# A change to a kernel

A Trainium2 kernel in Tile for eight cores. Each change is traced through the code before it is run; then its result is given, and at the end why.

## The inputs

From the reference program:

~~~python
kernel_name = 'mk_decoder_postln_d1_seqx_r4_f30bfd'
~~~

The reference program's inputs, by name, type and shape, before any split over the cores:

~~~text
x: bfloat16 [4, 512, 256]
ctx_1024: bfloat16 [4, 64, 256]
L0_attn_w_q: bfloat16 [256, 256]
L0_attn_w_k: bfloat16 [256, 256]
L0_attn_w_v: bfloat16 [256, 256]
L0_attn_w_o: bfloat16 [256, 256]
L0_xattn_wq: bfloat16 [256, 256]
L0_xattn_bq: bfloat16 [256]
L0_xattn_wk: bfloat16 [256, 256]
L0_xattn_bk: bfloat16 [256]
L0_xattn_wv: bfloat16 [256, 256]
L0_xattn_bv: bfloat16 [256]
L0_xattn_wo: bfloat16 [256, 256]
L0_xattn_bo: bfloat16 [256]
L0_ffn_router_w: bfloat16 [8, 256]
L0_ffn_w1: bfloat16 [8, 1024, 256]
L0_ffn_w2: bfloat16 [8, 256, 1024]
~~~

## The kernel

This version passes the check below.

~~~python
import concourse.bass as bass
import concourse.tile as tile
from concourse import mybir
from concourse.libnrt import PhysicalAddress, fabric_of
from concourse.masks import make_identity
BF = mybir.dt.bfloat16
F32 = mybir.dt.float32
I32 = mybir.dt.int32
ALU = mybir.AluOpType
ACT = mybir.ActivationFunctionType
AX = mybir.AxisListType
ET = mybir.EngineType
EIGHT = ("core_a", "core_b", "hbm")
FOUR = ("core_a", "core_b")
def input_shard_spec():
    return {
        "x": (FOUR, None, None),
        "ctx_1024": (FOUR, None, None),
        "L0_ffn_w1": (EIGHT, None, None),
        "L0_ffn_w2": (EIGHT, None, None),
    }
def kernel(tc, ins, outs):
    nc = tc.nc
    out = outs[0]
    x, ctx = ins["x"], ins["ctx_1024"]
    half = nc.sync.partition_id() % 2
    V, A, G, PE = nc.vector, nc.scalar, nc.gpsimd, nc.tensor
    ALONE = 4
    with tc.tile_pool(name="w", bufs=1) as W, tc.tile_pool(name="s", bufs=2) as S, tc.tile_pool(name="e", bufs=12) as E, \
            tc.tile_pool(name="h", bufs=6) as H, tc.tile_pool(name="p", bufs=1, space=bass.MemoryType.PSUM) as P:
        def psS():
            return P.tile([128, 1024], F32, name="ps_s", tag="s", bufs=2)
        def psM(dt=F32):
            return P.tile([128, 512 if dt == F32 else 1024], dt, name="ps_m", tag="m", bufs=2)
        def psO(dt=F32):
            return P.tile([128, 512 if dt == F32 else 1024], dt, name="ps_o", tag="o", bufs=1)
        def psA():
            return P.tile([128, 512], F32, name="ps_a", tag="a", bufs=1)
        def psL(dt=F32):
            return P.tile([128, 1024 if dt == F32 else 2048], dt, name="ps_l", tag="s", bufs=2)
        xin = W.tile([128, 4, 256], BF, name="xin")
        xown = W.tile([128, 2, 256], BF, name="xown")
        sw = W.tile([128, 4, 2, 256], BF, name="sw")
        xw = W.tile([128, 4, 2, 256], BF, name="xw")
        w1n = W.tile([128, 8, 256], BF, name="w1n")
        w2n = W.tile([128, 2, 1024], BF, name="w2n")
        ctxn = W.tile([64, 256], BF, name="ctxn")
        rwn = W.tile([8, 256], BF, name="rwn")
        bqk = W.tile([128, 2, 2], BF, name="bqk")
        bv = W.tile([1, 256], BF, name="bv")
        bo = W.tile([1, 256], BF, name="bo")
        def ldw(eng, dst, i, n):
            eng.dma_start(out=dst[:, i], in_=ins[n].rearrange("(c p) d -> p c d", p=128))
        ldw(A, sw, 1, "L0_attn_w_k")
        ldw(A, sw, 0, "L0_attn_w_q")
        for i in range(2):
            nc.sync.dma_start(out=xin[:, 2 * i:2 * i + 2, :], in_=x[0, 256 * i:256 * i + 256, :].rearrange("(c p) d -> p c d", p=128))
        A.preload_act_table_set("natural_log_exp_and_others")
        A.dma_start(out=w1n[:], in_=ins["L0_ffn_w1"][0].rearrange("(c p) d -> p c d", p=128))
        nc.sync.dma_start(out=w2n[:], in_=ins["L0_ffn_w2"][0].rearrange("(c p) d -> p c d", p=128))
        ldw(nc.sync, sw, 2, "L0_attn_w_v")
        ldw(nc.sync, sw, 3, "L0_attn_w_o")
        nc.sync.dma_start(out=xown[:], in_=x[0, bass.ds(half * 256, 256), :].rearrange("(c p) d -> p c d", p=128))
        nc.sync.dma_start(out=ctxn[:], in_=ctx[0])
        for i, n in ((1, "k"), (2, "v"), (0, "q"), (3, "o")):
            nc.sync.dma_start(out=xw[:, i], in_=ins["L0_xattn_w" + n].rearrange("(c p) d -> p c d", p=128))
        for i, n in enumerate(("q", "k")):
            nc.sync.dma_start(out=bqk[:, i], in_=ins["L0_xattn_b" + n].rearrange("(c p) -> p c", p=128))
        nc.sync.dma_start(out=bv[:], in_=ins["L0_xattn_bv"].rearrange("(o d) -> o d", o=1))
        nc.sync.dma_start(out=bo[:], in_=ins["L0_xattn_bo"].rearrange("(o d) -> o d", o=1))
        nc.sync.dma_start(out=rwn[:], in_=ins["L0_ffn_router_w"][:, :])
        kc = W.tile([1, 6], I32, name="kc")
        for i, v in enumerate((1, 128, 2, 8, 4, 256)):
            V.memset(kc[:, i:i + 1], v)
        junk = W.tile([128, 512], BF, name="junk")
        V.memset(junk[:], 0.0)
        def warm(ps, n, lhsT, rhs):
            for _ in range(n):
                PE.matmul(ps, lhsT, rhs, start=True, stop=True)
        ident = W.tile([128, 128], BF, name="ident")
        make_identity(nc, ident[:])
        pi = W.tile([128, 1], I32, name="pi")
        G.iota(pi[:], pattern=[[0, 1]], base=0, channel_multiplier=1)
        cg = W.tile([128, 8], F32, name="cg")
        G.iota(cg[:], pattern=[[1, 8]], base=0, channel_multiplier=0, allow_small_or_imprecise_dtypes=True)
        pg = W.tile([128, 1], I32, name="pg")
        V.tensor_scalar(pg[:], pi[:], 4, None, op0=ALU.logical_shift_right)
        pgf = W.tile([128, 1], F32, name="pgf")
        V.tensor_copy(pgf[:], pg[:])
        rowm = W.tile([128, 8], F32, name="rowm")
        V.tensor_scalar(rowm[:], cg[:], pgf[:], None, op0=ALU.is_equal)
        par1 = W.tile([128, 1], I32, name="par1")
        V.tensor_scalar(par1[:], pg[:], 1, None, op0=ALU.bitwise_and)
        msk = W.tile([128, 2], F32, name="msk")
        V.tensor_copy(msk[:, 1:2], par1[:])
        V.tensor_scalar(msk[:, 0:1], par1[:], -1.0, 1.0, op0=ALU.mult, op1=ALU.add)
        shift = W.tile([128, 1], F32, name="shift")
        G.memset(shift[:], -76.0)
        nhalf = W.tile([128, 1], F32, name="nhalf")
        G.memset(nhalf[:], -0.5)
        epst = W.tile([128, 1], F32, name="epst")
        G.memset(epst[:], 1e-5)
        va = W.tile([128, 4, 16, 17], BF, name="va")
        G.memset(va[:, :, :, 16:17], 1.0)
        ones = W.tile([128, 128], BF, name="ones")
        G.memset(ones[:], 1.0)
        v2b = W.tile([128, 8, 2, 17], BF, name="v2b")
        G.memset(v2b[:], 0.0)
        G.memset(v2b[0:64, :, 0, 16:17], 1.0)
        G.memset(v2b[64:128, :, 1, 16:17], 1.0)
        ebase = W.tile([128, 8], F32, name="ebase")
        G.memset(ebase[:], 2.718281828459045)
        tri = W.tile([128, 128], F32, name="tri")
        G.iota(tri[:], pattern=[[1, 128]], base=0, channel_multiplier=-1, allow_small_or_imprecise_dtypes=True)
        ups = W.tile([128, 128], BF, name="ups")
        G.tensor_scalar(ups[:], tri[:], 0.0, None, op0=ALU.is_gt)
        iof = W.tile([128, 128], F32, name="iof")
        G.iota(iof[:], pattern=[[1, 128]], base=1, channel_multiplier=0, allow_small_or_imprecise_dtypes=True)
        io1 = W.tile([128, 128], BF, name="io1")
        G.tensor_copy(io1[:], iof[:])
        NY = 3
        ySs = [W.tile([128, 4, 128], BF, name=f"yS{i}") for i in range(NY)]
        for i in range(NY):
            G.memset(ySs[i][:], 0.0)
        xT = W.tile([128, 2, 512], BF, name="xT")
        swT = W.tile([128, 4, 2, 256], BF, name="swT")
        kT = W.tile([128, 2, 2, 512], BF, name="kT")
        qs = W.tile([128, 2, 256], BF, name="qs")
        qz = W.tile([128, 2, 4, 256], BF, name="qz")
        V.memset(qz[:, 0].rearrange("p a b -> p (a b)"), 0.0)
        G.memset(qz[:, 1].rearrange("p a b -> p (a b)"), 0.0)
        rec = W.tile([128, 4, 16], F32, name="rec")
        ctxT = W.tile([128, 2, 128], BF, name="ctxT")
        rwT = W.tile([128, 2, 8], BF, name="rwT")
        k2T = W.tile([128, 2, 64], BF, name="k2T")
        k2b = W.tile([128, 2, 8, 64], BF, name="k2b")
        bqf = W.tile([128, 2, 2], F32, name="bqf")
        x2 = W.tile([128, 2, 256], BF, name="x2")
        Pm = W.tile([128, 2, 8, 128], BF, name="Pm")
        ws = W.tile([128, 2, 8], F32, name="ws")
        GT = W.tile([128, 2, 8, 128], BF, name="GT")
        xg = W.tile([128, 8, 4, 128], BF, name="xg")
        wown = [W.tile([128, 2048], BF, name=f"wown{i}") for i in range(2)]
        wall = [W.tile([128, 8, 2048], BF, name=f"wall{i}") for i in range(2)]
        res = W.tile([128, 2, 256], BF, name="res")
        rall = [W.tile([128, 8, 256], BF, name=f"rall{t}") for t in range(2)]
        def transposes(ps, srcs, w=128):
            for i, s in enumerate(srcs):
                p = s.shape[0]
                PE.transpose(ps[:s.shape[1], i * w:i * w + p], s, ident[:p, :p])
        def swtr(i, copy):
            ps = psM(BF)
            transposes(ps, [sw[:, i, t, c * 128:(c + 1) * 128] for c in range(2) for t in range(2)])
            copy(swT[:, i].rearrange("p c d -> p (c d)"), ps[:, 0:512])
        def xtr(i, copy):
            ps = psL(BF)
            transposes(ps, [xin[:, 2 * i + t, c * 128:(c + 1) * 128] for c in range(2) for t in range(2)])
            copy(xT[:, :, i * 256:i * 256 + 256], ps[:, 0:512].rearrange("p (c q) -> p c q", c=2))
        pqs = {}
        def qproj(c):
            pqs[c] = pq = psO()
            for k in range(2):
                PE.matmul(pq[:, 0:256], swT[:, 0, k, c * 128:(c + 1) * 128], xT[:, k, bass.ds(qoff, 256)], start=k == 0, stop=k == 1)
            if c == 0:
                for j in range(2):
                    r = slice(32 * j, 32 * j + 32)
                    V.tensor_copy(qz[r, c, j, 0:128], pq[r, 0:128])
            V.tensor_copy(qs[:, c, :], pq[:, 0:256])
            for j in (2, 3) if c == 0 else range(4):
                r = slice(32 * j, 32 * j + 32)
                V.tensor_copy(qz[r, c, j, :], qs[r, c, :])
        def kproj(c):
            pk = psM()
            for k in range(2):
                PE.matmul(pk[:], swT[:, 1, k, c * 128:(c + 1) * 128], xT[:, k, :], start=k == 0, stop=k == 1)
            for par in range(2):
                if c:
                    V.tensor_scalar(kT[:, c, par, :], pk[:], msk[:, par:par + 1], None, op0=ALU.mult)
                else:
                    A.activation(kT[:, c, par, :], pk[:], ACT.Copy, scale=msk[:, par:par + 1])
        def qrest():
            for j in range(2):
                r = slice(32 * j, 32 * j + 32)
                V.tensor_copy(qz[r, 0, j, 128:256], qs[r, 0, 128:256])
        es = {}
        pos_ = {}
        def scores(i):
            t, c, par, jj = i >> 3, (i >> 2) & 1, (i >> 1) & 1, i & 1
            ps = psS()
            for kt in range(4):
                PE.matmul(ps[:, kt * 256:kt * 256 + 256].rearrange("p (j q) -> p j q", j=2), kT[:, c, par, kt * 128:(kt + 1) * 128],
                          qz[:, c, 2 * jj:2 * jj + 2, t * 128:(t + 1) * 128], start=True, stop=True)
            e = E.tile([128, 4, 2, 128], BF, name="e")
            A.activation(e[:].rearrange("p a b c -> p (a b c)"), ps[:], ACT.Exp, scale=0.25, bias=shift[:])
            es[i] = e
        def norm(po, a, t, kind, h0, n):
            v = po.rearrange("p (h d) -> p h d", d=17)
            r = rec[:, kind * 2 + t, h0:h0 + n]
            V.reciprocal(r, v[:, :, 16])
            V.tensor_tensor(a.rearrange("p (h d) -> p h d", d=16), v[:, :, 0:16], r.unsqueeze(2).to_broadcast([128, n, 16]), op=ALU.mult)
        at = [S.tile([128, 256], BF, name="at") for _ in range(2)]
        aT = [S.tile([128, 2, 128], BF, name="aT") for _ in range(2)]
        def av(i):
            t, c, par, jj = i >> 3, (i >> 2) & 1, (i >> 1) & 1, i & 1
            if i % 4 == 0:
                pos_[t, c] = psA()
            po = pos_[t, c]
            for j2 in range(2):
                h = 4 * jj + 2 * j2 + par
                for kt in range(4):
                    PE.matmul(po[:, h * 17:h * 17 + 17], es[i][:, kt, j2, :], va[:, kt, c * 8 + h, :], start=kt == 0, stop=kt == 3)
            if i % 4 == 3:
                norm(po[:, 0:136], at[t][:, c * 128:(c + 1) * 128], t, 0, c * 8, 8)
        def avT(t, c):
            pt = psO(BF)
            transposes(pt, [at[t][:, c * 128:(c + 1) * 128]])
            V.tensor_copy(aT[t][:, c, :], pt[:, 0:128])
        def ln(src, dst, on_act):
            for _ in ln_parts(src, dst, on_act):
                pass
        def ln_parts(src, dst, on_act, act_applies=False):
            st = S.tile([128, 6], F32, name="ln_st")
            V.bn_stats(st[:], src)
            mv = S.tile([128, 2], F32, name="ln_mv")
            V.bn_aggr(mv[:], st[:])
            rs = S.tile([128, 1], F32, name="ln_rs")
            if on_act:
                A.activation(rs[:], mv[:, 1:2], ACT.Ln, bias=epst[:])
                A.activation(rs[:], rs[:], ACT.Exp, scale=-0.5)
            else:
                V.tensor_scalar(rs[:], mv[:, 1:2], 1e-5, None, op0=ALU.add)
                G.tensor_tensor(rs[:], rs[:], nhalf[:], op=ALU.pow)
            yield
            if act_applies:
                nb = S.tile([128, 1], F32, name="ln_nb")
                V.tensor_scalar(nb[:], mv[:, 0:1], rs[:], -1.0, op0=ALU.mult, op1=ALU.mult)
                A.activation(dst, src, ACT.Identity, scale=rs[:], bias=nb[:])
            else:
                V.tensor_scalar(dst, src, mv[:, 0:1], rs[:], op0=ALU.subtract, op1=ALU.mult)
        def gates(t, pe):
            zs = S.tile([128, 1], F32, name="zs")
            wr = S.tile([128, 8], BF, name="wr")
            V.tensor_reduce(zs[:], pe[:], axis=AX.X, op=ALU.add)
            V.reciprocal(zs[:], zs[:])
            V.tensor_scalar(wr[:], pe[:], zs[:], None, op0=ALU.mult)
            yield
            pw = psO() if t else psM()
            for e in range(8):
                PE.matmul(pw[:, e:e + 1], Pm[:, t, e, :], wr[:, e:e + 1], start=True, stop=True)
            if t and om:
                pf = pw[0:1, 8:9]
                PE.matmul(pf, om.pop()[:], ones[:, 0:1], start=True, stop=True)
                V.tensor_scalar(bad[:], pf, 127.5, None, op0=ALU.is_lt)
            V.tensor_copy(ws[:, t, :], pw[:, 0:8])
            yield
            for g in range(0, 8, 4 if t else 8):
                es = range(g, g + (4 if t else 8))
                pt = psO(BF) if t else psL(BF)
                transposes(pt, [Pm[:, t, e, :] for e in es])
                gt = GT[:, t, g:es[-1] + 1].rearrange("p a b -> p (a b)")
                V.tensor_copy(gt[:, 0:512], pt[:, 0:512])
                if not t:
                    A.copy(gt[:, 512:1024], pt[:, 512:1024])
                yield
        def chain(t, slow=False):
            pool = psL if t else psM
            late = psO if t else psM
            ps = pool()
            PE.matmul(ps[:, 0:256], ident[:], xown[:, t, :], start=True, stop=False)
            for k in range(2):
                PE.matmul(ps[:, 0:256], aT[t][:, k, :], swT[:, 3, k, :], start=False, stop=k == 1)
            x1 = S.tile([128, 256], BF, name="x1")
            seen[t] = aT[t][:, 1, :]
            yield from ln_parts(ps[:, 0:256], x1[:], slow)
            yield
            pt = pool(BF)
            transposes(pt, [x1[:, 0:128], x1[:, 128:256]])
            x1T = S.tile([128, 2, 128], BF, name="x1T")
            V.tensor_copy(x1T[:].rearrange("p a b -> p (a b)"), pt[:, 0:256])
            seen[t] = x1[:, 0:128]
            yield
            pq = pool()
            for c in range(2):
                for k in range(2):
                    PE.matmul(pq[:, c * 128:c * 128 + 128], xw[:, 0, k, c * 128:(c + 1) * 128], x1T[:, k, :], start=k == 0, stop=k == 1)
            q2T = S.tile([128, 2, 128], BF, name="q2T")
            e2 = S.tile([128, 8, 128], BF, name="e2")
            e2s[t] = e2
            seen[t] = x1T[:, 1, :]
            for c in range(2):
                V.tensor_scalar(q2T[:, c, :], pq[:, c * 128:c * 128 + 128], bqf[:, 0, c:c + 1], None, op0=ALU.add)
            yield
            for c in range(2):
                px = pool()
                if slow:
                    PE.matmul(px[:, 0:512], q2T[:, c, :], k2b[:, c].rearrange("p a b -> p (a b)"), start=True, stop=True)
                    pxv = px[:, 0:512].rearrange("p (h k) -> p h k", h=8)
                    mx = S.tile([128, 8], F32, name="mx")
                    V.tensor_reduce(mx[:], pxv, axis=AX.X, op=ALU.max)
                    d = S.tile([128, 8, 64], F32, name="d", bufs=1)
                    V.tensor_tensor(d[:], pxv, mx[:].unsqueeze(2).to_broadcast([128, 8, 64]), op=ALU.subtract)
                    ex = S.tile([128, 512], BF, name="ex", bufs=1)
                    A.activation(ex[:], d[:].rearrange("p a b -> p (a b)"), ACT.Exp, scale=0.25)
                    px = psO(BF)
                    transposes(px, [ex[:, j * 128:(j + 1) * 128] for j in range(4)])
                    V.tensor_copy(e2[:, c * 4:c * 4 + 4, :].rearrange("p a b -> p (a b)"), px[:, 0:512])
                    continue
                for j in range(4):
                    PE.matmul(px[:, j * 128:j * 128 + 128], k2b[:, c, 2 * j:2 * j + 2, :].rearrange("p a b -> p (a b)"), q2T[:, c, :], start=True, stop=True)
                A.activation(e2[:, c * 4:c * 4 + 4, :].rearrange("p a b -> p (a b)"), px[:, 0:512], ACT.Exp, scale=0.25)
            yield
            po = late()
            for cj in range(8):
                PE.matmul(po[:, cj * 34:cj * 34 + 34], e2[:, cj, :], v2b[:, cj].rearrange("p a b -> p (a b)"), start=True, stop=True)
            seen[t] = e2[:, 7, :]
            a2 = S.tile([128, 256], BF, name="a2")
            norm(po[:, 0:272], a2[:], t, 1, 0, 16)
            yield
            pt = late(BF)
            transposes(pt, [a2[:, 0:128], a2[:, 128:256]])
            a2T = S.tile([128, 2, 128], BF, name="a2T")
            V.tensor_copy(a2T[:].rearrange("p a b -> p (a b)"), pt[:, 0:256])
            seen[t] = a2[:, 0:128]
            yield
            ps = late()
            PE.matmul(ps[:, 0:256], ident[:], x1[:], start=True, stop=False)
            PE.matmul(ps[:, 0:256], ones[0:1, :], bo[:], start=False, stop=False)
            for k in range(2):
                PE.matmul(ps[:, 0:256], a2T[:, k, :], xw[:, 3, k, :], start=False, stop=k == 1)
            seen[t] = a2T[:, 1, :]
            yield from ln_parts(ps[:, 0:256], x2[:, t, :], slow)
            yield
            pt = late(BF)
            transposes(pt, [x2[:, t, 0:128], x2[:, t, 128:256]])
            x2T = S.tile([128, 2, 128], BF, name="x2T")
            V.tensor_copy(x2T[:].rearrange("p a b -> p (a b)"), pt[:, 0:256])
            seen[t] = x2[:, t, 0:128]
            yield
            pr = late()
            for k in range(2):
                PE.matmul(pr[:, 0:8], x2T[:, k, :], rwT[:, k, :], start=k == 0, stop=k == 1)
            seen[t] = x2T[:, 1, :]
            lg = S.tile([128, 8], F32, name="lg")
            V.tensor_copy(lg[:], pr[:, 0:8])
            m8 = S.tile([128, 8], F32, name="m8")
            V.max(m8[:], lg[:])
            cnt = S.tile([128, 8], BF, name="cnt")
            V.tensor_scalar(cnt[:], lg[:], m8[:, 1:2], None, op0=ALU.is_ge)
            pe = S.tile([128, 8], F32, name="pe")
            V.tensor_scalar(pe[:], lg[:], m8[:, 0:1], None, op0=ALU.subtract)
            if slow or t == 0:
                A.activation(pe[:], pe[:], ACT.Exp)
                pes[t] = pe
            else:
                G.tensor_tensor(pe[:], ebase[:], pe[:], op=ALU.pow)
            gate[t] = gates(t, pe)
            yield
            pc = late()
            PE.matmul(pc[:, 0:8], ups[:], cnt[:], start=True, stop=True)
            PE.matmul(pc[:, 8:16], ones[:], cnt[:], start=True, stop=True)
            if t:
                V.tensor_tensor(nreg[1][:], pc[0:1, 8:16], c0[:], op=ALU.max)
            else:
                V.tensor_scalar(nreg[0][:], pc[0:1, 8:8 + ALONE], 1.0, None, op0=ALU.max)
                V.tensor_scalar(c0[:, ALONE:], pc[0:1, 8 + ALONE:16], 1.0, None, op0=ALU.max)
            pos = S.tile([128, 8], F32, name="pos")
            V.scalar_tensor_tensor(pos[:], pc[:, 0:8], 1.0, cnt[:], op0=ALU.add, op1=ALU.mult)
            place = lambda e: V.tensor_scalar(Pm[:, t, e, :], io1[:], pos[:, e:e + 1], None, op0=ALU.is_equal)
            order = [*range(ALONE, 8), *range(ALONE)] if t else range(8)
            for e in order[:2]:
                place(e)
            yield
            if t:
                shapes(t)
                yield
            for i, e in enumerate(order):
                if t == 0 and i == 2:
                    shapes(0)
                    yield
                    place(2)
                    place(3)
                    yield
                elif t == 0 and i == 4:
                    for f in order[4:]:
                        place(f)
                    yield
                elif t and i < 3:
                    place(order[2 * i + 2])
                    place(order[2 * i + 3])
                pd = (late if i < 6 else psM)()
                for k in range(2):
                    w = 128 if e < ALONE else 256
                    PE.matmul(pd[:, k * w:k * w + 128], x2[:, t, k * 128:(k + 1) * 128], Pm[:, t, e, :], start=k == 0, stop=True, skip_group_check=True)
                src = pd[:, 0:2 * w].rearrange("p (k s) -> p k s", k=2)[:, :, 0:128]
                if e < ALONE:
                    dst = xg[:, e, 2 * t:2 * t + 2, :]
                    if t:
                        dst, src = dst.shape_from_register(DR[e]), src.shape_from_register(DR[e])
                else:
                    dst = xg[:, e].rearrange("p (k t) s -> p k t s", k=2)[:, :, t]
                    if t:
                        dst, src = dst.shape_from_register(DR[e]), src.shape_from_register(DR[e])
                (V.tensor_copy if t else A.copy)(dst, src)
                yield
        gate, SR, DR, e2s, pes, seen, hots = {}, {}, {}, {}, {}, {}, []
        zb = W.tile([128, 1], F32, name="zb")
        zj = W.tile([128, 1], F32, name="zj")
        def shapes(t):
            why = "a tile has 128 tokens"
            for et, eng in ((ET.DVE, V), (ET.PE, PE), (ET.Activation, A)):
                one, big, two, eight, four, wide = KC[et]
                _, ns = nc.values_load_multi_w_load_instructions(nreg[t][:], engines=[et], min_val=0, max_val=128, skip_runtime_bounds_check_because=why)
                def regs(first, es, dim):
                    r = [eng.shape_register(first + i) for i in range(len(es))]
                    for g in range(0, len(es), 4):
                        eng.move_shape(r[g:g + 4], [[(one, ns[e]), dim, (one, one), (one, one)] for e in es[g:g + 4]])
                    return dict(zip(es, r))
                alone = {ET.DVE: (big, two), ET.PE: (one, one), ET.Activation: (big, eight)}[et]
                both = {ET.DVE: (big, four), ET.PE: (big, two), ET.Activation: (big, eight)}[et]
                SR[et, t] = regs(4 * t, range(ALONE), alone)
                if t:
                    if et == ET.DVE:
                        DR.update(SR[et, t])
                        DR.update(regs(12, range(ALONE, 8), (wide, two)))
                    SR[et, 2] = regs(8, range(ALONE, 8), both)
        KC = {}
        def consts():
            for et in (ET.PE, ET.Activation, ET.DVE):
                KC[et] = nc.values_load_multi_w_load_instructions(kc[0:1, :], engines=[et], min_val=1, max_val=256, skip_runtime_bounds_check_because="constants")[1]
        c0 = W.tile([1, 8], F32, name="c0")
        G.memset(c0[:], 1.0)
        nreg = [W.tile([1, n], I32, name=f"nreg{n}") for n in (ALONE, 8)]
        def flipw(j, src, copy=V.tensor_copy):
            ps = psO(BF)
            transposes(ps, src)
            copy(wown[j // 2][:, j % 2 * 1024:(j % 2 + 1) * 1024], ps[:])
        def xprep():
            ps = psM(BF)
            for c in range(2):
                PE.transpose(ps[:, c * 64:c * 64 + 64], ctxn[:, c * 128:(c + 1) * 128], ident[0:64, 0:64])
                PE.transpose(ps[:, 128 + c * 8:136 + c * 8], rwn[:, c * 128:(c + 1) * 128], ident[0:8, 0:8])
            V.tensor_copy(ctxT[:].rearrange("p a (r b) -> p a r b", r=2), ps[:, 0:128].rearrange("p (a b) -> p a b", a=2).unsqueeze(2).to_broadcast([128, 2, 2, 64]))
            V.tensor_copy(rwT[:].rearrange("p a b -> p (a b)"), ps[:, 128:144])
            G.tensor_copy(bqf[:], bqk[:])
            yield
            ps = psM()
            for c in range(2):
                for k in range(2):
                    PE.matmul(ps[:, c * 64:c * 64 + 64], xw[:, 1, k, c * 128:(c + 1) * 128], ctxT[:, k, 0:64], start=k == 0, stop=k == 1)
            for c in range(2):
                V.tensor_scalar(k2T[:, c, :], ps[:, c * 64:c * 64 + 64], bqf[:, 1, c:c + 1], None, op0=ALU.add)
                G.tensor_tensor(k2b[:, c], k2T[:, c, :].unsqueeze(1).to_broadcast([128, 8, 64]), rowm[:].unsqueeze(2).to_broadcast([128, 8, 64]), op=ALU.mult)
            yield
            ps = psO()
            for k in range(2):
                PE.matmul(ps[:, 0:256], ctxT[:, k, :], xw[:, 2, k, :], start=k == 0, stop=False)
            PE.matmul(ps[:, 0:256], ones[0:1, 0:128], bv[:], start=False, stop=True)
            for r in range(2):
                o = ps[r * 64:r * 64 + 64, 0:256]
                pv = o.rearrange("p (s r d) -> p s r d", s=8, r=2)
                V.tensor_copy(v2b[r * 64:r * 64 + 64, :, r, 0:16], pv[:, :, r, :])
            yield
        def vprep():
            swtr(2, V.tensor_copy)
            yield
            for g in range(2):
                ps = psM()
                for i in range(2):
                    kt = 2 * g + i
                    for k in range(2):
                        PE.matmul(ps[:, i * 256:i * 256 + 256], xT[:, k, kt * 128:(kt + 1) * 128], swT[:, 2, k, :], start=k == 0, stop=k == 1)
                V.tensor_copy(va[:, 2 * g:2 * g + 2, :, 0:16], ps[:].rearrange("p (t h d) -> p t h d", t=2, d=16))
                yield
        def bcast(i):
            with tc.collective(replica_groups=[list(range(8))], shared_outs=[wall[i][:]], sems=1, stream=f"w{i}") as cc:
                (recv,) = cc.sems
                inc = cc.remote_dma_broadcast_einops(wall[i][:], wown[i][:], remote_sem=recv, repeat="R p f -> S p R f")
                cc.wait_inc(recv, inc, acquire=[wall[i][:]])
        step = lambda g, n=1: [next(g, None) for _ in range(n)]
        w1s = [[w1n[:, t, j * 128:(j + 1) * 128] for t in range(8)] for j in range(2)]
        w2s = [[w2n[:, c, h * 128:(h + 1) * 128] for h in range(j * 4, j * 4 + 4) for c in range(2)] for j in range(2)]
        vp, xp, ch = vprep(), xprep(), [chain(0), chain(1)]
        def hot(n, cols=128):
            if not hots:
                hots.append(psA())
            warm(hots[0][:, 0:cols], n, seen[1], junk[:, 0:cols])
        w1T = wall[0][:].rearrange("p e (k h) -> p e k h", k=2)
        w2T = wall[1][:].rearrange("p e (h d) -> p e h d", h=8)
        hts, yvs, acc, om = {}, {}, [], []
        bad = W.tile([1, 1], I32, name="bad")
        def check_sums():
            ok = S.tile([128, 64], F32, name="ok")
            rv = rec[:].rearrange("p a b -> p (a b)")
            V.tensor_scalar(ok[:], rv, 1e-36, None, op0=ALU.is_ge)
            V.scalar_tensor_tensor(ok[:], rv, 1e33, ok[:], op0=ALU.is_le, op1=ALU.mult)
            om = S.tile([128, 1], BF, name="om")
            V.tensor_reduce(om[:], ok[:], axis=AX.X, op=ALU.min)
            return om
        def zero():
            V.scalar_tensor_tensor(zb[:], e2s[1][:, 7, 0:1], 0.0, pes[0][:, 0:1], op0=ALU.mult, op1=ALU.mult)
            A.activation(zj[:], zb[:], ACT.Gelu)
        def up(u):
            t, e = u
            rp, ra = SR[ET.PE, t][e], SR[ET.Activation, t][e]
            for hq in range(2 if t == 2 else 1):
                ph = psS()
                if t == 2:
                    phv = ph[:].rearrange("p (i t s) -> p i t s", i=4, t=2)
                    rhs = [xg[:, e, 2 * k:2 * k + 2, :] for k in range(2)]
                else:
                    phv = ph[:].rearrange("p (i s) -> p i s", i=8)
                    rhs = [xg[:, e, 2 * t + k, :] for k in range(2)]
                for i in range(phv.shape[1]):
                    hc = hq * 4 + i
                    for k in range(2):
                        PE.matmul(phv[:, i].shape_from_register(rp), w1T[:, e, k, hc * 128:hc * 128 + 128], rhs[k].shape_from_register(rp), start=k == 0, stop=k == 1)
                hT = H.tile([128, 8, 128], BF, name="hT")
                A.activation(hT[:].shape_from_register(ra), ph[:].rearrange("p (a s) -> p a s", s=128).shape_from_register(ra), ACT.Gelu, bias=zb[:])
                hts[u, hq] = hT
                yield
        def down(u):
            t, e = u
            rp, rv = SR[ET.PE, t][e], SR[ET.DVE, t][e]
            n = 4 if t == 2 else 2
            py = psM()[:, 0:n * 128].rearrange("p (a s) -> p a s", s=128)
            pyv = py.rearrange("p (c t) s -> p c t s", c=2) if t == 2 else py
            for hq in range(n // 2):
                for i in range(16 // n):
                    hc = hq * 4 + i
                    hT = hts[u, hq][:, 2 * i:2 * i + 2, :] if t == 2 else hts[u, hq][:, i, :]
                    for c in range(2):
                        PE.matmul(pyv[:, c].shape_from_register(rp), w2T[:, e, hc, c * 128:c * 128 + 128], hT.shape_from_register(rp),
                                  start=(hc == 0 and c == 0), stop=hc == 7, skip_group_check=True)
                if hq == n // 2 - 1:
                    yS = ySs[seq.index(u) % NY][:, 0:n, :]
                    V.tensor_copy(yS.shape_from_register(rv), py.shape_from_register(rv))
                yield
        def flip(u):
            t, e = u
            pt = (psO if t else psM)(BF)
            yS = ySs[seq.index(u) % NY]
            ts = range(2) if t == 2 else (t,)
            transposes(pt, [yS[:, c * len(ts) + i, :] for i in range(len(ts)) for c in range(2)])
            yv = S.tile([128, 2, 256], BF, name="yv", bufs=4)
            for i, tt in enumerate(ts):
                V.tensor_scalar(yv[:, i, :], pt[:, i * 256:i * 256 + 256], ws[:, tt, e:e + 1], None, op0=ALU.mult)
            yvs[u] = yv
        def resid(t):
            if t == 0:
                acc.append(psA())
            PE.matmul(acc[-1][:, t * 256:t * 256 + 256], ident[:], x2[:, t, :], start=t == 0, stop=False, skip_group_check=True)
        def comb(u):
            t, e = u
            for i, tt in enumerate(range(2) if t == 2 else (t,)):
                PE.matmul(acc[-1][:, tt * 256:tt * 256 + 256], GT[:, tt, e, :], yvs[u][:, i, :], start=False, stop=u == seq[-1], skip_group_check=True)
        seq = [(0, e) for e in range(ALONE)] + [(2, e) for e in range(ALONE, 8)] + [(1, e) for e in range(ALONE)]
        ch0 = lambda n=1: step(ch[0], n)
        ch1 = lambda n=1: step(ch[1], n)
        with tc.manual_schedule(engines={ET.PE}):
            qoff = (nc.tensor.partition_id() % 2) * 256
            consts()
            warm(psS()[:, 0:512], 3, junk[:, 0:128], junk[:])
            swtr(1, V.tensor_copy)
            xtr(0, A.copy)
            xtr(1, V.tensor_copy)
            swtr(0, V.tensor_copy)
            qproj(0)
            kproj(0)
            scores(0)
            scores(1)
            kproj(1)
            qproj(1)
        qrest()
        flips = w1s + w2s
        F = lambda f: lambda: flipw(f, flips[f])
        vps, X, C = (lambda: step(vp)), (lambda: step(xp)), ch0
        plan = {
            0: [vps],
            1: [F(0)],
            2: [vps],
            3: [F(1), lambda: bcast(0)],
            4: [vps],
            5: [lambda: swtr(3, V.tensor_copy), X],
            6: [0, 1],
            7: [2, 3],
            8: [4, 5],
            9: [(0, 0), 6, 7],
            10: [X, (0, 1)],
            11: [8, C],
            12: [9, 10, F(2)],
            13: [11, C],
            14: [12, (1, 0), C],
            15: [13, 14, 15, (1, 1), ch1, lambda: flipw(3, flips[3], A.copy), lambda: bcast(1), C, C, ch1, X],
        }
        upg = [up(u) for u in seq]
        N = len(seq)
        def U(i):
            step(upg[i])
        with tc.manual_schedule(engines={ET.PE, ET.DVE}):
            for i in range(16):
                if i < 14:
                    scores(i + 2)
                for f in plan[i]:
                    if isinstance(f, int):
                        av(f)
                    elif isinstance(f, tuple):
                        avT(*f)
                    else:
                        f()
            hot(5)
            ch1()
            hot(3)
            ch1()
            ch0()
            hot(4)
            ch1()
            ch0()
            hot(5)
            ch1()
            seen[1] = e2s[1][:, 3, :]
            ch0()
            hot(3)
            ch1()
            hot(5)
            ch0()
            ch1()
            ch0()
            hot(5)
            ch0()
            hot(12)
            ch0()
            zero()
            hot(9)
            ch0(2)
            hot(6)
            ch1()
            ch1()
            ch0()
            ch0()
            hot(2)
            ch1()
            hot(2)
            U(0)
            U(1)
            ch0(2)
            hot(2)
            ch1()
            step(down(seq[0]))
            ch0()
            step(gate[0])
            hot(5)
            ch1()
            U(2)
            ch1()
            U(3)
            ch1()
            ch0()
            step(gate[0])
            step(down(seq[1]))
            step(gate[0])
            U(4)
            ch1()
            step(down(seq[2]))
            ch0()
            flip(seq[0])
            ch1()
            U(4)
            step(gate[1])
            ch0()
            ch1()
            flip(seq[1])
            resid(0)
            comb(seq[0])
            U(5)
            om.append(check_sums())
            step(down(seq[3]))
            ch0()
            ch1()
            flip(seq[2])
            step(gate[1])
            ch1()
            comb(seq[1])
            ch1()
            fin = ln_parts(acc[-1][:, 0:256], res[:, 0, :], False, True)
            for i in range(4, N + 1):
                dn = down(seq[i]) if i < N else iter(())
                un = upg[i + 1] if i + 1 < N else iter(())
                if i in (10, 11):
                    step(fin)
                if i == 4:
                    step(gate[1])
                step(un)
                step(dn)
                if i == 6:
                    resid(1)
                flip(seq[i - 1])
                if i == 4:
                    step(gate[1])
                step(upg[6] if i == 4 else un)
                step(dn)
                if i < 10:
                    comb(seq[i - 2])
                elif i == 12:
                    for u in seq[8:]:
                        comb(u)
            ln(acc[-1][:, 256:512], res[:, 1, :], False)
        def slow_attention(t):
            for c in range(2):
                po = psA()
                for h in range(8):
                    ps = psS()
                    PE.matmul(ps[:, 0:512], qz[:, c, h >> 1, t * 128:(t + 1) * 128], kT[:, c, h & 1, :], start=True, stop=True)
                    nm = S.tile([128, 1], F32, name="nm")
                    V.tensor_reduce(nm[:], ps[:, 0:512], axis=AX.X, op=ALU.max)
                    V.tensor_scalar(nm[:], nm[:], -0.25, None, op0=ALU.mult)
                    ex = S.tile([128, 512], BF, name="ex", bufs=1)
                    A.activation(ex[:], ps[:, 0:512], ACT.Exp, scale=0.25, bias=nm[:])
                    pt = psM(BF)
                    transposes(pt, [ex[:, kt * 128:(kt + 1) * 128] for kt in range(4)])
                    eT = S.tile([128, 512], BF, name="eT", bufs=1)
                    V.tensor_copy(eT[:], pt[:, 0:512])
                    for kt in range(4):
                        PE.matmul(po[:, h * 17:h * 17 + 17], eT[:, kt * 128:(kt + 1) * 128], va[:, kt, c * 8 + h, :], start=kt == 0, stop=kt == 3)
                norm(po[:, 0:136], at[t][:, c * 128:(c + 1) * 128], t, 0, c * 8, 8)
                avT(t, c)
        def slow_path():
            for t in range(2):
                slow_attention(t)
                step(chain(t, True), 40)
                step(gate[t], 5)
            resid(0)
            resid(1)
            for u in seq:
                step(up(u), 3)
                step(down(u), 3)
                flip(u)
                comb(u)
            for t in range(2):
                ln(acc[-1][:, t * 256:t * 256 + 256], res[:, t, :], True)
        DISP = (ET.PE, ET.Activation, ET.DVE)
        regs = {et: nc.values_load_multi_w_load_instructions(bad[0:1, 0:1], engines=[et], min_val=0, max_val=1, skip_runtime_bounds_check_because="a flag")[1][0] for et in DISP}
        for arm in tc.Switch(regs, 2):
            if arm == 1:
                slow_path()
        of = out.rearrange("b s d -> (b s) d").rearrange("(r t p) d -> p r t d", r=8, t=2)
        fabric = fabric_of("TRN2")
        def route(src, dst):
            return fabric.reachable_engines(src.rid, src.se_id, dst.rid, dst.se_id)
        with tc.collective(replica_groups=[list(range(8))], shared_outs=[r[:] for r in rall], sems=2, stream="out") as cc:
            for arm in tc.SwitchCoreId([ET.Pool, ET.SP], n=128):
                chip = [PhysicalAddress.from_rid_pnc(arm.pa.rid, p) for p in range(8)]
                root = next(p for p in chip if p.to_logical() % 8 == 0)
                rank = arm.logical % 8
                if rank:
                    for t in range(2):
                        cc.remote_dma(rall[t][:, rank, :], res[:, t, :], remote_sem=cc.sems[t], dma_engine_mask=route(arm.pa, root), pid=root.pnc, routing_id=root.rid)
                else:
                    cc.wait_entry_barrier(synchronizes=[r[:] for r in rall])
                    nc.sync.dma_start(out=of[:, 0, :, :], in_=res[:])
                    got = sum(route(p, root).bit_count() for p in chip if p.to_logical() % 8)
                    for t in range(2):
                        cc.wait_inc(cc.sems[t], got, acquire=[rall[t][:]])
                        nc.sync.dma_start(out=of[:, 1:8, t, :], in_=rall[t][:, 1:8, :])
~~~

## The check

Each version is built for the chip and then run in the instruction-level simulator with its race detector on. The run must end, and the outputs must be finite and agree with the reference within bounds. A version can fail by a data race, a semaphore race, a deadlock, NaN or inf, wrong values, a read of memory that it has not written, or a refusal by the build. The simulator fills memory that was never written with NaN and refuses most reads of bytes that still belong to an earlier tile. Tile gives a tile its slot at its first write; tiles of one tag take their slots in the order in which the code first writes them, while other ready work may be reordered; a deadlock over slots is found when the kernel is built. The race detector takes semaphore waits and drains, with what follows from them, as order. Queue order serves between TensorE's matmuls and transposes, except in the row-tile case below; on another engine it does not order a compute instruction's write after an earlier compute instruction's read, whatever the distance. It also counts as data races, when nothing orders them, two engines on one PSUM bank and 32-partition quadrant, reads included; two matmuls from different row tiles of one tiling mode into one bank and quadrant; and two Pool instructions in which different Q7 cores both read or both write the same 16 partitions, the cores being counted from each operand's start partition. A wait on an engine's compute instruction covers its earlier compute instructions. Most reads of SBUF or PSUM bytes last written under another tensor's name are refused, padding included.

## Change 1, to the kernel above

~~~diff
--- before.py
+++ after.py
@@ -646,19 +646,21 @@
             hot(2)
             ch1()
             step(down(seq[0]))
+            hot(3)
+            ch1()
+            hot(2)
+            U(2)
+            ch1()
+            U(3)
+            ch0()
+            ch1()
+            step(down(seq[1]))
+            hot(2)
             ch0()
             step(gate[0])
-            hot(5)
-            ch1()
-            U(2)
-            ch1()
-            U(3)
-            ch1()
-            ch0()
-            step(gate[0])
-            step(down(seq[1]))
-            step(gate[0])
+            hot(2)
             U(4)
+            step(gate[0], 2)
             ch1()
             step(down(seq[2]))
             ch0()
~~~

### Trace

1. The diff, in order.
   - Hunk a, after `step(down(seq[0]))`: adds `hot(3)`, `ch1()`, `hot(2)`, `U(2)`, `ch1()`, `U(3)`, `ch0()`, `ch1()`, `step(down(seq[1]))`, `hot(2)`, before the kept `ch0()` and `step(gate[0])`. Tags a, o, s, m.
   - Hunk b: removes the old `hot(5)`, three `ch1()`, `U(2)`, `U(3)`, one `ch0()`, `down(seq[1])` and two gate steps.
   - Hunk c: `hot(2)` before `U(4)`, then `step(gate[0], 2)` after it; tags a, s, m; buffers `ws`, `GT`.

2. Generator totals. Old region through `step(down(seq[2]))` and the `ch0()` after it: `ch1` four, `ch0` three, `gate[0]` three. New: `ch1` 3+1, `ch0` 2+1, gate 1+2. Later steps therefore start from the same generator state; of the generator steps, only the order inside the region differs.

3. Positions. `chain(0)` by yields: 11 is the router, 12 the counts and places 0,1; 13 and 14 dispatch experts 0 and 1; 15 `shapes(0)`; 16 places 2,3; 17 and 18 dispatch 2 and 3; 19 places 4..7; 20 to 23 dispatch 4..7. The plan spends 5 `C`; the calls up to `down(seq[0])` bring it to 18. `chain(1)` stands at 12 there; 13 is `shapes(1)`, 14 dispatches expert 4, 15 expert 5, 16 expert 6.

4. Do `U(2)` and `U(3)`, now ahead of `ch0` step 19, read unwritten `xg`? They read `xg[:, 2, 0:2]` and `xg[:, 3, 0:2]`, written by steps 17 and 18 through `A.copy`. Both came with `ch0(2)` before `down(seq[0])`. `SR[ET.PE, 0]` came with step 15. Written.

5. Does `U(4)` have everything? Its unit is (2, 4). `SR[et, 2]` is set in `chain(1)` step 13, the first new `ch1()`. `xg[:, 4]` gets t=1 in step 14 and t=0 in `ch0` step 20, the kept `ch0()` ahead of `U(4)`. Step 20 needs `Pm[:, 0, 4]`, placed by step 19, which sits between `U(3)` and the third `ch1()`. Both halves are issued first, and Tile tracks the cross-engine dependencies.

6. Gates. Step one needs `pe`, made by `ch0` step 11. Step two multiplies `Pm[:, t, e, :]` for all eight e; 4..7 come at step 19, earlier. Step three transposes the same `Pm` into `psL(BF)`. `om` is still empty, and the branch using it needs t=1 anyway.

7. Tag s, two slots. New first writes: `U(0)`, `U(1)`, `U(2)`, `U(3)`, `U(4)`, gate `pt`, second half of `U(4)`. `U(2)` waits for the Gelu of `U(0)`, `U(3)` for that of `U(1)`, `U(4)` for that of `U(2)`, `pt` for that of `U(3)`, the second half for that of `U(4)`. Each release hangs on work written earlier, so no cycle forms with PE and DVE in code order. `pt` holds 8×128 bf16, 2 KiB, one bank; `V.tensor_copy` and `A.copy` read it on two engines, a pair in one tensor which Tile serializes by bank.

8. Tags m and o. Tag m: `down(seq[0])`, `down(seq[1])`, `pd` of step 20, gate `pw`, `down(seq[2])`, `pd` of step 21; each is evacuated within its own step. Tag o: `pd` of `chain(1)` steps 14, 15, 16, each copied by DVE in its step. Could one tile outlive a later one in its tag? None spans a yield here.

9. Tag a has one slot. `hots[0]` is written by every `hot`; the last is now the `hot(2)` before `U(4)`. The next claim is `resid(0)`, after `flip(seq[1])`, so the old tile ends first. The stationary operand is `seen[1]`, set at `chain(1)` step 11 to `x2T[:, 1, :]`, written; `junk` is zeroed. `start=True, stop=True` into a bank nobody reads adds only PE writes, ordered by the queue: the Trainium skill's PSUM page says PSUM writes land in issue order.

10. Tag hT, six slots: `U(0)` to `U(3)` take four, `U(4)` the fifth and sixth. `ySs` indices 0, 1, 2 belong to downs 0, 1, 2, and `flip(seq[0])` still precedes `down(seq[3])`. S tags `zs` and `wr` have two slots and one user per t. No reuse conflict.

11. Weighing: every moved consumer keeps its producer ahead of it, and slot order has no backward release. The riskiest new access is `pt` of `gate[0]` after `U(4)` in tag s; the earlier Gelu of `U(3)` closes it. A pass is forecast.

Verdict before the run: it passes the check (chance of passing: 95 in 100).

### Result

The version passed the check.

## Why change 1 passed

A near version read memory that it had not written, or went out of bounds:

~~~text
concourse.bass_interp.WorkerFailure: Worker process crashed during simulation: 1 (exit code 1), 2 (exit code 1), 4 (exit code 1), 5 (exit code 1), 6 (exit code 1), 7 (exit code 1)
Worker 1 raised RuntimeError: Attempt to read data for sbuf tensor GT_217 (id: 55) accessed memory that's uninitialized
(The other workers' errors are in this exception's `raised`, and on stderr.)
~~~

From that version to this one:

~~~diff
--- before.py
+++ after.py
@@ -659,7 +659,7 @@
             ch0()
             step(gate[0])
-            hot(6)
+            hot(2)
             U(4)
-            step(gate[0])
+            step(gate[0], 2)
             ch1()
             step(down(seq[2]))
~~~

The point most easily broken is the number of times `gate[0]` is advanced. `gates(0, pe)` needs three resumptions: the first builds `wr`. The second runs the matmuls on `Pm` and writes `ws[:, 0]`. The third transposes `Pm` into `pt` and fills `GT[:, 0]` through `V.tensor_copy` and `A.copy`. No later fast-path line advances it; afterwards only `step(gate[1])` appears, and `slow_path()` makes its own gate.

Change 1 moves those resumptions. It keeps `step(gate[0])` before `U(4)` and puts `step(gate[0], 2)` after it, 1 + 2 = 3. So `GT[:, 0]` is written before `comb(seq[0])` reads `GT[:, tt, e, :]`.

The near version had a single `step(gate[0])` after `U(4)`, 1 + 1 = 2. Its second resumption still wrote `ws`, so `flip(seq[0])` had its scale, but the third never ran. The message names exactly the remaining buffer, `GT_217`, as uninitialized; it does not name the reader, likely `comb(seq[0])`, the first in code order. The other differing line, `hot(6)` against `hot(2)`, only changes the number of warm-up matmuls and writes no `GT`.

The rule comes from the code: `step` calls `next(g, None)` once per count, so a generator resumed too few times silently leaves its tail unemitted. The check then refuses the unwritten read.

On a chip. No chip run of this version is shown, and a pass in the simulator leaves that open.

The trace in hindsight. The forecast was right. Step 2 decided it: it counted three resumptions of `gate[0]` before and "1+2" after, and step 6 took them one by one and placed the readers of `ws[:, 0]` and `GT[:, 0]`, `flip(seq[0])` and `comb(seq[0])`, after them. Recounting gives 18 resumptions of `chain(0)` and 12 of `chain(1)` at `down(seq[0])`, as step 3 says. The pass also settles for the simulator the slot order of tag s in step 7 and the later `hot` calls of step 9. Step 11 ranked the slot of `pt` as riskiest; the near version's failure shows that the resumption count was the closer danger.

To carry over. When calls that advance a generator are moved or merged in a hand-ordered kernel, count the resumptions up to its first consumer and match them to the yields, because `next(g, None)` gives no error when the last part is never emitted.
